# Two-layer graph kernel: spacer instructions, place of the weight-range reduction on the pool queue, and slot guard of the first-layer binarise step

A Trainium2 kernel in raw Bass, reviewed for correctness before it was run.

## The reference

~~~python
import numpy as np
import jax
import jax.numpy as jnp
def _softmax(x, axis=-1):
    return jax.nn.softmax(x, axis=axis)
def _gelu(x):
    return jax.nn.gelu(x, approximate=True)
def _silu(x):
    return jax.nn.silu(x)
def _sigmoid(x):
    return jax.nn.sigmoid(x)
def _layernorm(x, axis=-1, eps=1e-05):
    m = jnp.mean(x, axis=axis, keepdims=True)
    v = jnp.var(x, axis=axis, keepdims=True)
    return (x - m) / jnp.sqrt(v + eps)
def _scatter_add(tgt, idx, src, axis=0):
    return tgt.at[idx].add(src)
def _segment_sum(src, seg, n):
    return jax.ops.segment_sum(src, seg, n)
kernel_name = 'mk_adj_resnorm_d2_adj_r2_883d06'
def setup_inputs(seed: int=0):
    np.random.seed(seed)
    _w = jnp.asarray
    def _rec_inputs():
        import jax
        import jax.numpy as jnp
        _gk = jax.random.key(seed)
        x = -0.0002928 + 1 * jax.random.normal(jax.random.fold_in(_gk, 1), (4096, 128), jnp.float32)
        _a = jax.random.bernoulli(jax.random.fold_in(_gk, 2), 0.000488281, (4096, 4096))
        _a = jnp.logical_or(_a, jnp.swapaxes(_a, -1, -2))
        _a = jnp.logical_or(_a, jnp.eye(4096, dtype=bool))
        adj = _a.astype(jnp.int32)
        return (x, adj)
    x, adj = _rec_inputs()
    def _L0_gnn_setup():
        import jax, jax.numpy as jnp
        import numpy as np
        N = 8192
        D = 128
        key = jax.random.key(seed)
        k1, k2, k3, k4 = jax.random.split(key, 4)
        x = jax.random.normal(k1, (N, D), dtype=jnp.float32)
        adj = jax.random.randint(k2, (N, N), 0, 2, dtype=jnp.int32)
        W = jax.random.normal(k3, (D, D), dtype=jnp.float32) * 0.05
        b = jax.random.normal(k4, (D,), dtype=jnp.float32) * 0.05
        return {'x': x, 'adj': adj, 'W': W, 'b': b}
    _L0_gnn_all = _L0_gnn_setup()
    _L0_gnn_in = {k: v for k, v in _L0_gnn_all.items() if k in ('W', 'b')}
    del _L0_gnn_all
    def _L1_gnn_setup():
        import jax, jax.numpy as jnp
        import numpy as np
        ALPHA = 0.2
        NEG_INF = -9000000000000000.0
        N, F_IN, F_OUT = (4096, 128, 128)
        key = jax.random.key(seed)
        k_h, k_adj, k_W, k_a = jax.random.split(key, 4)
        h = jax.random.normal(k_h, (N, F_IN), dtype=jnp.float32)
        adj = jax.random.randint(k_adj, (N, N), 0, 2, dtype=jnp.int32)
        gain = 1.414
        limit_W = gain * np.sqrt(6.0 / (F_IN + F_OUT))
        W = jax.random.uniform(k_W, (F_IN, F_OUT), dtype=jnp.float32, minval=-limit_W, maxval=limit_W)
        limit_a = gain * np.sqrt(6.0 / (2 * F_OUT + 1))
        a = jax.random.uniform(k_a, (2 * F_OUT, 1), dtype=jnp.float32, minval=-limit_a, maxval=limit_a)
        return {'h': h, 'adj': adj, 'W': W, 'a': a}
    _L1_gnn_all = _L1_gnn_setup()
    _L1_gnn_in = {k: v for k, v in _L1_gnn_all.items() if k in ('W', 'a')}
    del _L1_gnn_all
    return {'x': x, 'adj': adj, 'L0_gnn_W': _L0_gnn_in['W'], 'L0_gnn_b': _L0_gnn_in['b'], 'L1_gnn_W': _L1_gnn_in['W'], 'L1_gnn_a': _L1_gnn_in['a']}
def reference(x, adj, L0_gnn_W, L0_gnn_b, L1_gnn_W, L1_gnn_a):
    import jax
    import jax.numpy as jnp
    def _L0_gnn_ref(x, adj, W, b):
        import jax, jax.numpy as jnp
        import numpy as np
        N = 8192
        D = 128
        a = (adj == 1).astype(x.dtype)
        deg = jnp.sum(a, axis=1, keepdims=True)
        agg = jnp.einsum('ij,jf->if', a, x) / deg
        return agg @ W.T + b
    def _L1_gnn_ref(h, adj, W, a):
        import jax, jax.numpy as jnp
        import numpy as np
        ALPHA = 0.2
        NEG_INF = -9000000000000000.0
        N, F_IN, F_OUT = (4096, 128, 128)
        Wh = h @ W
        a1, a2 = (a[:F_OUT, 0], a[F_OUT:, 0])
        f1 = Wh @ a1
        f2 = Wh @ a2
        e = jax.nn.leaky_relu(f1[:, None] + f2[None, :], negative_slope=ALPHA)
        e = jnp.where(adj > 0, e, NEG_INF)
        attention = jax.nn.softmax(e, axis=1)
        h_prime = attention @ Wh
        return jax.nn.elu(h_prime)
    x = _layernorm(x + _L0_gnn_ref(x, adj, L0_gnn_W, L0_gnn_b), axis=-1)
    x = _layernorm(x + _L1_gnn_ref(x, adj, L1_gnn_W, L1_gnn_a), axis=-1)
    return x
_drawn_inputs = setup_inputs
def setup_inputs(seed=0):
    import zlib
    import numpy as np
    out = dict(_drawn_inputs(seed))
    spreads = {}
    factors = {}
    for name, (base, spread) in spreads.items():
        noise = np.random.default_rng([zlib.crc32(name.encode()), seed]).standard_normal(out[name].shape)
        drawn = base * np.exp(spread * noise) if base else spread * noise
        out[name] = jnp.asarray(drawn.astype(out[name].dtype))
    for name, factor in factors.items():
        out[name] = (out[name] * factor).astype(out[name].dtype)
    return out
~~~

## The kernel before

This version deadlocked:

~~~text
DeadlockException: Deadlock detected!
simulate(): machine quiescent with 65 timeline(s) still parked — deadlock:
  core 0 I-1375: parked on DeviceAcquire { device: Engine { engine: PE, component: WAIT_STAGE }, role: OTHER, parts: DeviceParts { mask: 65535, mode: 0 } }
  core 0 I-1375: parked on SemWait { wait: SyncWait { sync_type: semaphore, id: 117, ant_name: Some("x_parts_ready"), wait_mode: sem_ge_imm, wait_value: Some(1), wait_reg: None }, receive_overhead_ns: 29 }
  core 0 I-1376: parked on DeviceAcquire { device: Engine { engine: PE, component: WAIT_STAGE }, role: OTHER, parts: DeviceParts { mask: 65535, mode: 0 } }
  core 0 I-1377: parked on DeviceAcquire { device: Engine { engine: PE, component: WAIT_STAGE }, role: OTHER, parts: DeviceParts { mask: 65535, mode: 0 } }
  core 0 I-1378: parked on DeviceAcquire { device: Engine { engine: PE, component: WAIT_STAGE }, role: OTHER, parts: DeviceParts { mask: 65535, mode: 0 } }
  core 0 I-1379: parked on DeviceAcquire { device: Engine { engine: PE, component: WAIT_STAGE }, role: OTHER, parts: DeviceParts { mask: 65535, mode: 0 } }
  core 0 I-1380: parked on DeviceAcquire { device: Engine { engine: PE, component: WAIT_STAGE }, role: OTHER, parts: DeviceParts { mask: 65535, mode: 0 } }
  core 0 I-1381: parked on DeviceAcquire { device: Engine { engine: PE, component: WAIT_STAGE }, role: OTHER, parts: DeviceParts { mask: 65535, mode: 0 } }
[cut]
~~~

~~~python
from contextlib import ExitStack
import concourse.bass as bass
from concourse import mybir
ALU = mybir.AluOpType
ACT = mybir.ActivationFunctionType
AX = mybir.AxisListType
F32, BF16, F16 = mybir.dt.float32, mybir.dt.bfloat16, mybir.dt.float16
I32, I8 = mybir.dt.int32, mybir.dt.int8
P = 128
N = 4096
F = 128
NT = N // P
GI = 512
NG = N // GI
IT = GI // P
CJ = 2
NC = NT // CJ
SLOTS = 4
XW = 3 * F + 1
HW = F + 1
VW = 2 * HW
RING = 4
EPS = 1e-5
ALPHA = 0.2
EXP_BITS = 0x7F800000
MAN_BITS = 0x007FFFFF
BITS_64 = 0x42800000
def build(nc, x_tiles, adj_tiles, w0t, b0, w1, w1t, a_cols, out_tiles):
    ctx = ExitStack()
    with ctx:
        def sb(name, shape, dt):
            return ctx.enter_context(nc.sbuf_tensor(name, shape, dt))
        def sem(name):
            return ctx.enter_context(nc.semaphore(name))
        x1_dram = nc.dram_tensor("x1_scratch", [NG, P, IT * F], F32, kind="Internal").ap()
        f1_dram = nc.dram_tensor("f1_scratch", [NG, 1, GI], F32, kind="Internal").ap()
        v_dram = nc.dram_tensor("v_scratch", [NG, P, IT * 2 * VW], F16, kind="Internal").ap()
        mask = sb("mask", [P, NG, NT * GI], I8)
        first_arena = sb("first_arena", [P, NT * XW + SLOTS * CJ * GI * 2], BF16)
        second_arena = sb("second_arena", [P, 10304], BF16)
        xparts = first_arena[:, 0:NT * XW].rearrange("p (t c) -> p t c", t=NT)
        adj_in = first_arena[:, NT * XW:].bitcast(I32).rearrange("p (s c) -> p s c", s=SLOTS)
        a01 = second_arena[:, 0:SLOTS * CJ * GI].rearrange("p (s c) -> p s c", s=SLOTS)
        mid_at = SLOTS * CJ * GI
        def mid(n, width=IT * F):
            return second_arena[:, mid_at + 1032 * n:mid_at + 1032 * n + 2 * width].bitcast(F32)
        node = mid(0)
        node_t = mid(1)
        x_res = mid(2)
        wh = mid(3, IT * HW).rearrange("p (t c) -> p t c", t=IT)
        v_new = second_arena[:, mid_at + 4 * 1032:mid_at + 6 * 1032].bitcast(F16).rearrange(
            "p (t k c) -> p t k c", t=IT, k=2)
        x_all = mask[:, NG - 1, :].bitcast(F32).rearrange("p (t c) -> p t c", t=NT)
        x_rest = mask[:, NG - 2, :].bitcast(F32).rearrange("p (t c) -> p t c", t=NT)
        v_all = first_arena[:, 0:NT * 2 * VW].bitcast(F16).rearrange("p (t k c) -> p t k c", t=NT, k=2)
        y_code = second_arena[:, 0:RING * GI].rearrange("p (s c) -> p s c", s=RING)
        n_pos = second_arena[:, RING * GI:2 * RING * GI].rearrange("p (s c) -> p s c", s=RING)
        n_neg = second_arena[:, 2 * RING * GI:3 * RING * GI].rearrange("p (s c) -> p s c", s=RING)
        f1_rows = second_arena[:, 3 * RING * GI:3 * RING * GI + 4 * GI].bitcast(F32)
        x1_back = sb("x1_back", [P, IT * F], F32)
        pos_sum = sb("pos_sum", [P, IT, VW], F32)
        both = pos_sum
        joined = sb("joined", [P, IT, HW], F32)
        h = sb("h", [P, IT * F], F32)
        h_exp = sb("h_exp", [P, IT * F], F32)
        ident = sb("ident", [P, P], F32)
        w0t_sb = sb("w0t_sb", [P, F], F32)
        w1_sb = sb("w1_sb", [P, F + 2], F32)
        w1t_sb = sb("w1t_sb", [P, F], F32)
        a_sb = sb("a_sb", [P, 2], F32)
        b_rows = sb("b_rows", [P, F], F32)
        wa_wide = sb("wa_wide", [P, P], F32)
        w_lim = sb("w_lim", [P, 4], F32)
        w_pow = sb("w_pow", [P, 1], F32)
        w_inv = sb("w_inv", [P, 1], F32)
        half = sb("half", [P, 1], F32)
        minus_half = sb("minus_half", [P, IT], F32)
        rdeg = sb("rdeg", [P, IT], F32)
        stats = sb("stats", [P, IT, 6], F32)
        moments = sb("moments", [P, IT, 2], F32)
        vare = sb("vare", [P, IT], F32)
        rstd = sb("rstd", [P, IT], F32)
        rden = sb("rden", [P, IT], F32)
        f_cols = sb("f_cols", [P, NT, 2], F32)
        thr = sb("thr", [P, NT], F32)
        weight = sb("weight", [P, NT, 2], F32)
        mant = sb("mant", [P, NT, 2], F32)
        scale = sb("scale", [P, NT, 2], F32)
        neg_scale = sb("neg_scale", [P, NT], F32)
        row_arg = sb("row_arg", [P, 2, NT], F32)
        row_fac = sb("row_fac", [P, 2, NT], F32)
        f1_out = sb("f1_out", [1, GI], F32)
        acc = ctx.enter_context(nc.psum_tensor("acc", [P, 8, 512], F32))
        sums = acc[:, 0:IT, :]
        agg_t_ps = acc[:, 4, :]
        lin_ps = acc[:, 5, :]
        x1_t_ps = acc[:, 6, :]
        wh_ps = acc[:, 6:8, 0:2 * (F + 2)].rearrange("p b (t c) -> p b t c", t=2)
        f1_ps = acc[:, 4, :]
        wa_ps = acc[:, 5, 0:2]
        w_landed = sem("w_landed")
        x_landed = sem("x_landed")
        adj_landed = [sem(f"adj_landed{i}") for i in range(SLOTS)]
        xres_landed = sem("xres_landed")
        ident_ready = sem("ident_ready")
        consts_ready = sem("consts_ready")
        w_max_ready = sem("w_max_ready")
        w_all_ready = sem("w_all_ready")
        w_step = sem("w_step")
        wa_ready = sem("wa_ready")
        weights_ready = sem("weights_ready")
        x_hi_ready = sem("x_hi_ready")
        x_rest_ready = sem("x_rest_ready")
        x_mid_ready = sem("x_mid_ready")
        x_parts_ready = sem("x_parts_ready")
        a01_ready = sem("a01_ready")
        mask_ready = sem("mask_ready")
        chunk_used = sem("chunk_used")
        sums_ready = sem("sums_ready")
        sums_read = sem("sums_read")
        rdeg_ready = sem("rdeg_ready")
        agg_t_ready = sem("agg_t_ready")
        agg_t_copied = sem("agg_t_copied")
        lin_ready = sem("lin_ready")
        xb_ready = sem("xb_ready")
        y_ready = sem("y_ready")
        stats_ready = sem("stats_ready")
        moments_ready = sem("moments_ready")
        pool_step = sem("pool_step")
        rstd_ready = sem("rstd_ready")
        x1_ready = sem("x1_ready")
        x1_stored = sem("x1_stored")
        x1_t_ready = sem("x1_t_ready")
        x1_t_copied = sem("x1_t_copied")
        wh_ready = sem("wh_ready")
        f_copied = sem("f_copied")
        wh_copied = sem("wh_copied")
        f1_copied = sem("f1_copied")
        f1_stored = sem("f1_stored")
        weight_ready = sem("weight_ready")
        mant_ready = sem("mant_ready")
        v_hi_ready = sem("v_hi_ready")
        v_lo_ready = sem("v_lo_ready")
        v_stored = sem("v_stored")
        v_landed = sem("v_landed")
        f1_landed = [sem("f1_landed_even"), sem("f1_landed_odd")]
        row_arg_ready = sem("row_arg_ready")
        row_fac_ready = sem("row_fac_ready")
        code_ready = sem("code_ready")
        pos_ready = sem("pos_ready")
        neg_ready = sem("neg_ready")
        tile_used = sem("tile_used")
        acc_ready = sem("acc_ready")
        pos_read = sem("pos_read")
        acc_read = sem("acc_read")
        joined_ready = sem("joined_ready")
        rden_ready = sem("rden_ready")
        neg_part_ready = sem("neg_part_ready")
        exp_ready = sem("exp_ready")
        x1_back_landed = sem("x1_back_landed")
        res_ready = sem("res_ready")
        stats2_ready = sem("stats2_ready")
        moments2_ready = sem("moments2_ready")
        normed = sem("normed")
        out_landed = sem("out_landed")
        block = ctx.enter_context(nc.Block())
        @block.sync
        def _(sp):
            def load_chunks(g, first=False):
                for c in range(NC):
                    s = c % SLOTS
                    if not (first and c < SLOTS):
                        sp.wait_ge(a01_ready, g * NC + (c - SLOTS + 1))
                        sp.wait_ge(mask_ready, g * NC + (c - SLOTS + 1))
                    sp.dma_start(adj_in[:, s, :],
                                 adj_tiles[bass.ds(g, 1), :, c * CJ * GI:(c + 1) * CJ * GI].rearrange(
                                     "g p n -> (g p) n")).then_inc(adj_landed[s], 16)
            QX = NT // 4
            sp.dma_start(x_all[:, 0:QX, :], x_tiles[:, 0:QX, :]).then_inc(x_landed, 16)
            for c in range(SLOTS):
                sp.dma_start(adj_in[:, c, :], adj_tiles[0, :, c * CJ * GI:(c + 1) * CJ * GI]).then_inc(
                    adj_landed[c], 16)
            for c in range(SLOTS, NC):
                sp.wait_ge(a01_ready, c - SLOTS + 1)
                sp.wait_ge(mask_ready, c - SLOTS + 1)
                sp.dma_start(adj_in[:, c % SLOTS, :], adj_tiles[0, :, c * CJ * GI:(c + 1) * CJ * GI]).then_inc(
                    adj_landed[c % SLOTS], 16)
            with sp.Fori(1, NG) as g:
                load_chunks(g)
            sp.wait_ge(chunk_used, NG * NC)
            sp.wait_ge(a01_ready, NG * NC)
            sp.wait_ge(mask_ready, NG * NC)
            for g in range(NG):
                sp.wait_ge(v_stored, 16 * (g + 1))
                if g == NG - 1:
                    sp.wait_ge(x1_stored, 16 * NG)
                    sp.wait_ge(f1_stored, 16 * NG)
                    for k in range(2):
                        sp.dma_start(f1_rows[:, k * GI:(k + 1) * GI],
                                     f1_dram[k].to_broadcast([P, GI])).then_inc(f1_landed[k], 16)
                sp.dma_start(v_all[:, g * IT:(g + 1) * IT, :, :].rearrange("p t k c -> p (t k c)"),
                             v_dram[g]).then_inc(v_landed, 16)
            with sp.Fori(0, NG // 2 - 1) as k:
                for odd in range(2):
                    sp.wait_ge(code_ready, (k * 2 + (odd + 1)) * NT)
                    sp.dma_start(f1_rows[:, odd * GI:(odd + 1) * GI],
                                 f1_dram[bass.ds(k * 2 + (2 + odd), 1)].rearrange("g a n -> (g a) n")
                                 .to_broadcast([P, GI])).then_inc(f1_landed[odd], 16)
        @block.gpsimd
        def _(pool):
            def alone():
                pool.wait_ge(ident_ready, 1)
            nc.gpsimd.memset(ident[:], 1.0).then_inc(ident_ready, 1)
            pool.wait_ge(ident_ready, 1)
            nc.gpsimd.affine_select(out=ident[:], in_=ident[:], compare_op=ALU.is_equal, fill=0.0, base=0,
                                    pattern=[[-1, P]], channel_multiplier=1).then_inc(ident_ready, 1)
            nc.gpsimd.memset(minus_half[:], -0.5).then_inc(consts_ready, 1)
            nc.gpsimd.memset(wh[:, :, F:HW], 1.0).then_inc(consts_ready, 1)
            pool.wait_ge(w_max_ready, 1)
            nc.gpsimd.partition_all_reduce(w_lim[:, 3:4], w_lim[:, 2:3], P, bass.bass_isa.ReduceOp.max).then_inc(
                w_all_ready, 1)
            for k in range(NG):
                t = slice(k * IT, (k + 1) * IT)
                pool.wait_ge(x_hi_ready, k + 1)
                nc.gpsimd.tensor_tensor(x_rest[:, t, :], x_all[:, t, :], xparts[:, t, 0:F],
                                        ALU.subtract).then_inc(x_rest_ready, 1)
                pool.wait_ge(x_mid_ready, k + 1)
                nc.gpsimd.tensor_tensor(xparts[:, t, 2 * F:3 * F], x_rest[:, t, :], xparts[:, t, F:2 * F],
                                        ALU.subtract).then_inc(x_parts_ready, 1)
            def rsqrt(n_moments, done, step):
                pool.wait_ge(n_moments[0], n_moments[1])
                alone()
                nc.gpsimd.tensor_scalar(vare[:], moments[:, :, 1], EPS, 0.0, ALU.add, ALU.add).then_inc(pool_step, 1)
                pool.wait_ge(pool_step, step)
                nc.gpsimd.tensor_tensor(rstd[:], vare[:], minus_half[:], ALU.pow).then_inc(done, 1)
            def first_layer_rows(g):
                pool.dma_start(x_res, x_tiles[:, bass.ds(g * IT, IT), :].rearrange("p t c -> p (t c)")).then_inc(
                    xres_landed, 16)
                pool.wait_ge(xres_landed, g * 16 + 16)
                for t in range(IT):
                    last = nc.gpsimd.tensor_tensor(x_res[:, t * F:(t + 1) * F], x_res[:, t * F:(t + 1) * F],
                                                   b_rows[:], ALU.add)
                last.then_inc(xb_ready, 1)
                rsqrt((moments_ready, g * IT + IT), rstd_ready, g + 1)
                pool.wait_ge(x1_ready, g * IT + IT)
                pool.dma_start(x1_dram[bass.ds(g, 1)].rearrange("g p n -> (g p) n"), node).then_inc(x1_stored, 16)
                pool.wait_ge(f1_copied, g + 1)
                pool.dma_start(f1_dram[bass.ds(g, 1)].rearrange("g a n -> (g a) n"), f1_out[:]).then_inc(
                    f1_stored, 16)
                pool.wait_ge(v_lo_ready, g * 2 * IT + 2 * IT)
                pool.dma_start(v_dram[bass.ds(g, 1)].rearrange("g p n -> (g p) n"),
                               v_new.rearrange("p t k c -> p (t k c)")).then_inc(v_stored, 16)
            pool.wait_ge(w_landed, 16 * 5)
            with pool.Fori(0, NG) as g:
                first_layer_rows(g)
            with pool.Fori(0, NG) as g:
                pool.wait_ge(v_stored, 16 * NG)
                pool.wait_ge(x1_stored, 16 * NG)
                pool.dma_start(x1_back[:], x1_dram[bass.ds(g, 1)].rearrange("g p n -> (g p) n")).then_inc(
                    x1_back_landed, 16)
                base = g * 5 + NG
                pool.wait_ge(acc_read, g * IT + IT)
                nc.gpsimd.tensor_tensor(joined[:], both[:, :, 0:HW], both[:, :, HW:VW], ALU.add).then_inc(
                    joined_ready, 1)
                pool.wait_ge(rden_ready, g + 1)
                alone()
                for t in range(IT):
                    last = nc.gpsimd.tensor_scalar(h[:, t * F:(t + 1) * F], joined[:, t, 0:F], rden[:, t:t + 1],
                                                   w_pow[:], ALU.mult, ALU.mult)
                last.then_inc(pool_step, 1)
                pool.wait_ge(pool_step, base + 1)
                alone()
                nc.gpsimd.tensor_scalar(h_exp[:], h[:], 0.0, 0.0, ALU.min, ALU.add).then_inc(neg_part_ready, 1)
                nc.gpsimd.tensor_scalar(h[:], h[:], 0.0, -1.0, ALU.max, ALU.add).then_inc(pool_step, 1)
                pool.wait_ge(pool_step, base + 2)
                pool.wait_ge(x1_back_landed, g * 16 + 16)
                nc.gpsimd.tensor_tensor(h[:], h[:], x1_back[:], ALU.add).then_inc(pool_step, 1)
                pool.wait_ge(pool_step, base + 3)
                pool.wait_ge(exp_ready, g + 1)
                nc.gpsimd.tensor_tensor(h[:], h[:], h_exp[:], ALU.add).then_inc(res_ready, 1)
                pool.wait_ge(moments2_ready, g * IT + IT)
                alone()
                nc.gpsimd.tensor_scalar(vare[:], moments[:, :, 1], EPS, 0.0, ALU.add, ALU.add).then_inc(pool_step, 1)
                pool.wait_ge(pool_step, base + 4)
                nc.gpsimd.tensor_tensor(rstd[:], vare[:], minus_half[:], ALU.pow).then_inc(pool_step, 1)
                pool.wait_ge(pool_step, base + 5)
                alone()
                for t in range(IT):
                    last = nc.gpsimd.tensor_scalar(h[:, t * F:(t + 1) * F], h[:, t * F:(t + 1) * F],
                                                   moments[:, t, 0:1], rstd[:, t:t + 1], ALU.subtract, ALU.mult)
                last.then_inc(normed, 1)
                pool.wait_ge(normed, g + 1)
                pool.dma_start(out_tiles[:, bass.ds(g * IT, IT), :].rearrange("p t c -> p (t c)"), h[:]).then_inc(
                    out_landed, 16)
                pool.wait_ge(out_landed, g * 16 + 16)
        @block.scalar
        def _(act):
            act.dma_start(w1_sb[:, 0:F], w1).then_inc(w_landed, 16)
            act.dma_start(w1t_sb[:], w1t).then_inc(w_landed, 16)
            act.dma_start(w0t_sb[:], w0t).then_inc(w_landed, 16)
            act.dma_start(a_sb[:], a_cols).then_inc(w_landed, 16)
            act.dma_start(b_rows[:], b0.to_broadcast([P, F])).then_inc(w_landed, 16)
            QX = NT // 4
            for q in range(1, 4):
                act.dma_start(x_all[:, q * QX:(q + 1) * QX, :], x_tiles[:, q * QX:(q + 1) * QX, :]).then_inc(
                    x_landed, 16)
            def keep_mask(g, c, lap):
                act.wait_ge(adj_landed[c % SLOTS], lap)
                nc.scalar.activation(mask[:, bass.ds(g, 1), c * CJ * GI:(c + 1) * CJ * GI].rearrange(
                    "p g n -> p (g n)"), adj_in[:, c % SLOTS, :], ACT.Sign, bias=half[:], scale=1.0).then_inc(
                        mask_ready, 1)
            def weights_of_nodes(g):
                act.wait_ge(f_copied, g + 1)
                nc.scalar.activation(weight[:, bass.ds(g * IT, IT), 0:1], f_cols[:, bass.ds(g * IT, IT), 1:2],
                                     ACT.Exp)
                nc.scalar.activation(weight[:, bass.ds(g * IT, IT), 1:2], f_cols[:, bass.ds(g * IT, IT), 1:2],
                                     ACT.Exp, scale=ALPHA).then_inc(weight_ready, 1)
                act.wait_ge(mant_ready, g + 1)
                act.wait_ge(wh_copied, g + 1)
            def high_parts(g, first=False):
                if not first:
                    act.wait_ge(v_stored, g * 16)
                for t in range(IT):
                    for k in range(2):
                        nc.scalar.activation(v_new[:, t, k, 0:HW], wh[:, t, :], ACT.Copy,
                                             scale=mant[:, bass.ds(g * IT + t, 1), k:k + 1].rearrange(
                                                 "p t k -> p (t k)")).then_inc(v_hi_ready, 1)
            act.wait_ge(consts_ready, 3)
            for c in range(NC):
                keep_mask(0, c, 16 * (c // SLOTS + 1))
            laps = NC // SLOTS
            def group(g, first=False):
                for c in range(NC):
                    keep_mask(g, c, g * 16 * laps + 16 * (c // SLOTS + 1))
                weights_of_nodes(g - 1)
                high_parts(g - 1, first)
            act.wait_ge(x_parts_ready, NG)
            group(1, True)
            with act.Fori(2, NG) as g:
                group(g)
            weights_of_nodes(NG - 1)
            high_parts(NG - 1)
            act.wait_ge(row_arg_ready, 1)
            nc.scalar.activation(row_fac[:], row_arg[:], ACT.Exp).then_inc(row_fac_ready, 1)
            act.wait_ge(row_fac_ready, 1)
            def positive_tile(g, jt, s):
                act.wait_ge(code_ready, g * NT + (jt + 1))
                if not (isinstance(g, int) and g == 0 and isinstance(jt, int)):
                    act.wait_ge(tile_used, g * NT + (jt - (RING - 1)))
                nc.scalar.activation(n_pos[:, s, :], y_code[:, s, :], ACT.Relu,
                                     bias=neg_scale[:, bass.ds(jt, 1)],
                                     scale=scale[:, bass.ds(jt, 1), 0:1].rearrange("p t k -> p (t k)")).then_inc(
                                         pos_ready, 1)
            def read_positive(g, first=False):
                for t in range(IT):
                    if t < IT - 1:
                        act.wait_ge(acc_ready, g * (IT - 1) + (t + 1))
                    else:
                        act.wait_ge(tile_used, g * NT + NT)
                    if not first:
                        act.wait_ge(joined_ready, g)
                    nc.scalar.activation(pos_sum[:, t, :], acc[:, 2 * t, 0:VW], ACT.Copy,
                                         scale=row_fac[:, 0, bass.ds(g * IT + t, 1)]).then_inc(pos_read, 1)
            def elu_exp(g):
                act.wait_ge(neg_part_ready, g + 1)
                nc.scalar.activation(h_exp[:], h_exp[:], ACT.Exp).then_inc(exp_ready, 1)
            def quads(g, q0, q1):
                with act.Fori(q0, q1) as q:
                    for s in range(RING):
                        positive_tile(g, q * RING + s, s)
            def group1(g, tail=True, first=False):
                for s in range(2):
                    positive_tile(g, s, s)
                if tail:
                    read_positive(g - 1, first)
                for s in range(2, RING):
                    positive_tile(g, s, s)
                quads(g, 1, 4)
                if tail:
                    elu_exp(g - 1)
                quads(g, 4, NT // RING)
            group1(0, tail=False)
            group1(1, first=True)
            with act.Fori(2, NG) as g:
                group1(g)
            read_positive(NG - 1)
            elu_exp(NG - 1)
        @block.tensor
        def _(pe):
            pe.wait_ge(w_landed, 16 * 5)
            nc.tensor.matmul(wa_ps, w1t_sb[:], a_sb[:], start=True, stop=True).then_inc(wa_ready, 1)
            def chunk(g, c):
                pe.wait_ge(a01_ready, g * NC + (c + 1))
                if isinstance(g, int) and c % 2 == 0:
                    pe.wait_ge(x_parts_ready, c // 2 + 1)
                for j in range(CJ):
                    jt = c * CJ + j
                    for t in range(IT):
                        if jt == 0 and not (isinstance(g, int)):
                            pe.wait_ge(sums_read, g * IT + (t - IT + 1))
                        mm = nc.tensor.matmul(sums[:, t, 0:XW],
                                              a01[:, c % SLOTS, j * GI + t * P:j * GI + (t + 1) * P],
                                              xparts[:, jt, :], start=(jt == 0), stop=(jt == NT - 1))
                        if j == CJ - 1 and t == IT - 1:
                            mm.then_inc(chunk_used, 1)
                        elif jt == NT - 1:
                            mm.then_inc(sums_ready, 1)
            def turn_sums(g):
                pe.wait_ge(sums_read, g * IT + IT)
                for t in range(IT):
                    mm = nc.tensor.transpose(agg_t_ps[:, t * P:(t + 1) * P], node[:, t * F:(t + 1) * F], ident[:])
                mm.then_inc(agg_t_ready, 1)
            def linear(g):
                pe.wait_ge(agg_t_copied, g + 1)
                for t in range(IT):
                    mm = nc.tensor.matmul(lin_ps[:, t * F:(t + 1) * F], node_t[:, t * P:(t + 1) * P], w0t_sb[:],
                                          start=True, stop=True)
                mm.then_inc(lin_ready, 1)
            def turn_x1(g):
                pe.wait_ge(x1_ready, g * IT + IT)
                for t in range(IT):
                    mm = nc.tensor.transpose(x1_t_ps[:, t * P:(t + 1) * P], node[:, t * F:(t + 1) * F], ident[:])
                mm.then_inc(x1_t_ready, 1)
            def project(g):
                pe.wait_ge(x1_t_copied, g + 1)
                for t in range(IT):
                    nc.tensor.matmul(wh_ps[:, t // 2, t % 2, :], node_t[:, t * P:(t + 1) * P], w1_sb[:],
                                     start=True, stop=True)
                nc.tensor.matmul(f1_ps, wa_wide[:], node_t, start=True, stop=True).then_inc(wh_ready, 1)
            pe.wait_ge(ident_ready, 2)
            def run_chunks(g, c0, c1):
                for c in range(c0, c1):
                    chunk(g, c)
            def group(g):
                run_chunks(g, 0, 4)
                turn_sums(g - 1)
                run_chunks(g, 4, 7)
                linear(g - 1)
                run_chunks(g, 7, 11)
                turn_x1(g - 1)
                run_chunks(g, 11, 14)
                project(g - 1)
                run_chunks(g, 14, NC)
            run_chunks(0, 0, NC)
            pe.wait_ge(weights_ready, 1)
            with pe.Fori(1, NG) as g:
                group(g)
            turn_sums(NG - 1)
            linear(NG - 1)
            turn_x1(NG - 1)
            project(NG - 1)
            def tile(g, jt, s, start, stop):
                pe.wait_ge(pos_ready, g * NT + (jt + 1))
                pe.wait_ge(neg_ready, g * NT + (jt + 1))
                for t in range(IT):
                    if start and not isinstance(g, int):
                        pe.wait_ge(acc_read, g * IT + (t + 1 - IT))
                    for k, tiles in enumerate((n_pos, n_neg)):
                        mm = nc.tensor.matmul(acc[:, 2 * t + k, 0:VW], tiles[:, s, t * P:(t + 1) * P],
                                              v_all[:, bass.ds(jt, 1), k, :].rearrange("p t c -> p (t c)"),
                                              start=start, stop=stop)
                    if t == IT - 1:
                        mm.then_inc(tile_used, 1)
                    elif stop:
                        mm.then_inc(acc_ready, 1)
            def group1(g):
                if isinstance(g, int):
                    pe.wait_ge(v_landed, 16 * NG)
                for s in range(RING):
                    tile(g, s, s, s == 0, False)
                with pe.Fori(1, NT // RING - 1) as q:
                    for s in range(RING):
                        tile(g, q * RING + s, s, False, False)
                for s in range(RING):
                    tile(g, NT - RING + s, s, False, s == RING - 1)
            pe.wait_ge(wh_copied, NG)
            pe.wait_ge(f1_copied, NG)
            group1(0)
            with pe.Fori(1, NG) as g:
                group1(g)
        @block.vector
        def _(dve):
            def alone():
                dve.wait_ge(w_landed, 16)
            nc.vector.memset(half[:], -0.5).then_inc(consts_ready, 1)
            nc.vector.memset(xparts[:, :, 3 * F:XW], 1.0).then_inc(w_step, 1)
            for k in range(NG):
                t = slice(k * IT, (k + 1) * IT)
                dve.wait_ge(x_landed, 64)
                nc.vector.tensor_copy(xparts[:, t, 0:F], x_all[:, t, :]).then_inc(x_hi_ready, 1)
            def binarise(g, c, lap):
                s = c % SLOTS
                dve.wait_ge(adj_landed[s], lap)
                if not (isinstance(g, int) and c < SLOTS):
                    dve.wait_ge(chunk_used, g * NC + (c - SLOTS + 1))
                nc.vector.tensor_scalar(a01[:, s, :], adj_in[:, s, :], 1.0, None, ALU.is_equal).then_inc(a01_ready, 1)
            def middle_part(k):
                t = slice(k * IT, (k + 1) * IT)
                dve.wait_ge(x_rest_ready, k + 1)
                nc.vector.tensor_copy(xparts[:, t, F:2 * F], x_rest[:, t, :]).then_inc(x_mid_ready, 1)
            for c in range(NC):
                binarise(0, c, 16 * (c // SLOTS + 1))
                if c % 2 == 0:
                    middle_part(c // 2)
            dve.wait_ge(w_landed, 16 * 5)
            nc.vector.tensor_reduce(w_lim[:, 0:1], w1_sb[:, 0:F], AX.X, ALU.max).then_inc(w_step, 1)
            nc.vector.tensor_reduce(w_lim[:, 1:2], w1_sb[:, 0:F], AX.X, ALU.min).then_inc(w_step, 1)
            dve.wait_ge(w_step, 3)
            nc.vector.scalar_tensor_tensor(w_lim[:, 2:3], w_lim[:, 1:2], -1.0, w_lim[:, 0:1], ALU.mult,
                                           ALU.max).then_inc(w_max_ready, 1)
            dve.wait_ge(w_all_ready, 1)
            nc.vector.tensor_scalar(w_lim[:, 2:3], w_lim[:, 3:4], 1e-30, 1e37, ALU.max, ALU.min).then_inc(w_step, 1)
            dve.wait_ge(w_step, 4)
            nc.vector.tensor_scalar(w_pow[:].bitcast(I32), w_lim[:, 2:3].bitcast(I32), EXP_BITS, None,
                                    ALU.bitwise_and).then_inc(w_step, 1)
            dve.wait_ge(w_step, 5)
            nc.vector.reciprocal(w_inv[:], w_pow[:]).then_inc(w_step, 1)
            dve.wait_ge(w_step, 6)
            nc.vector.tensor_scalar(w1_sb[:, 0:F], w1_sb[:, 0:F], w_inv[:], None, ALU.mult).then_inc(w_step, 1)
            dve.wait_ge(wa_ready, 1)
            nc.vector.tensor_copy(w1_sb[:, F:F + 2], wa_ps).then_inc(w_step, 1)
            dve.wait_ge(w_step, 8)
            nc.vector.tensor_copy(wa_wide[:], w1_sb[:, F:F + 1].to_broadcast([P, P])).then_inc(weights_ready, 1)
            laps = NC // SLOTS
            def read_sums(g, first=False):
                if not first:
                    dve.wait_ge(x1_stored, g * 16)
                for t in range(IT):
                    if t < IT - 1:
                        dve.wait_ge(sums_ready, g * (IT - 1) + (t + 1))
                    else:
                        dve.wait_ge(chunk_used, g * NC + NC)
                    nc.vector.reciprocal(rdeg[:, t:t + 1], sums[:, t, 3 * F:XW])
                    nc.vector.tensor_reduce(node[:, t * F:(t + 1) * F],
                                            sums[:, t, 0:3 * F].rearrange("p (k f) -> p f k", k=3),
                                            AX.X, ALU.add).then_inc(sums_read, 1)
            def copy_sums_t(g):
                dve.wait_ge(agg_t_ready, g + 1)
                nc.vector.tensor_copy(node_t, agg_t_ps).then_inc(agg_t_copied, 1)
            def residual(g):
                dve.wait_ge(lin_ready, g + 1)
                dve.wait_ge(xb_ready, g + 1)
                for t in range(IT):
                    f = slice(t * F, (t + 1) * F)
                    nc.vector.scalar_tensor_tensor(node[:, f], lin_ps[:, f], rdeg[:, t:t + 1], x_res[:, f],
                                                   ALU.mult, ALU.add).then_inc(y_ready, 1)
                for t in range(IT):
                    dve.wait_ge(y_ready, g * IT + (t + 1))
                    nc.vector.bn_stats(stats[:, t, :], node[:, t * F:(t + 1) * F]).then_inc(stats_ready, 1)
                for t in range(IT):
                    dve.wait_ge(stats_ready, g * IT + (t + 1))
                    alone()
                    nc.vector.bn_aggr(moments[:, t, :], stats[:, t, :]).then_inc(moments_ready, 1)
            def normalise(g):
                dve.wait_ge(rstd_ready, g + 1)
                for t in range(IT):
                    f = slice(t * F, (t + 1) * F)
                    nc.vector.tensor_scalar(node[:, f], node[:, f], moments[:, t, 0:1], rstd[:, t:t + 1],
                                            ALU.subtract, ALU.mult).then_inc(x1_ready, 1)
            def copy_x1_t(g):
                dve.wait_ge(x1_t_ready, g + 1)
                nc.vector.tensor_copy(node_t, x1_t_ps).then_inc(x1_t_copied, 1)
            def take_projections(g, first=False):
                dve.wait_ge(wh_ready, g + 1)
                fc = f_cols[:, bass.ds(g * IT, IT), :]
                nc.vector.tensor_copy(fc.rearrange("p (b t) c -> p b t c", b=2), wh_ps[:, :, :, F:F + 2]).then_inc(
                    f_copied, 1)
                nc.vector.tensor_copy(wh[:, :, 0:F].rearrange("p (b t) c -> p b t c", b=2),
                                      wh_ps[:, :, :, 0:F]).then_inc(wh_copied, 1)
                if not first:
                    dve.wait_ge(f1_stored, g * 16)
                nc.vector.tensor_copy(f1_out[:], f1_ps[0:1, :]).then_inc(f1_copied, 1)
                dve.wait_ge(f_copied, g + 1)
                nc.vector.tensor_scalar(thr[:, bass.ds(g * IT, IT)],
                                        f_cols[:, bass.ds(g * IT, IT), 1:2].rearrange("p t k -> p (t k)"),
                                        -1.0, None, ALU.mult)
                dve.wait_ge(weight_ready, g + 1)
                wt = weight[:, bass.ds(g * IT, IT), :].bitcast(I32)
                nc.vector.tensor_scalar(scale[:, bass.ds(g * IT, IT), :].bitcast(I32), wt, EXP_BITS, None,
                                        ALU.bitwise_and)
                nc.vector.tensor_scalar(mant[:, bass.ds(g * IT, IT), :].bitcast(I32), wt, MAN_BITS, BITS_64,
                                        ALU.bitwise_and, ALU.bitwise_or).then_inc(mant_ready, 1)
            def low_parts(g):
                for t in range(IT):
                    for k in range(2):
                        dve.wait_ge(v_hi_ready, g * 2 * IT + (2 * t + k + 1))
                        nc.vector.scalar_tensor_tensor(
                            v_new[:, t, k, HW:VW], wh[:, t, :],
                            mant[:, bass.ds(g * IT + t, 1), k:k + 1].rearrange("p t k -> p (t k)"),
                            v_new[:, t, k, 0:HW], ALU.mult, ALU.subtract).then_inc(v_lo_ready, 1)
            def group(g, first=False):
                def run(c0, c1):
                    for c in range(c0, c1):
                        binarise(g, c, g * 16 * laps + 16 * (c // SLOTS + 1))
                run(0, 2)
                read_sums(g - 1, first)
                run(2, 6)
                copy_sums_t(g - 1)
                run(6, 9)
                residual(g - 1)
                run(9, 11)
                normalise(g - 1)
                run(11, 13)
                copy_x1_t(g - 1)
                run(13, NC)
                take_projections(g - 1, first)
                low_parts(g - 1)
            group(1, True)
            with dve.Fori(2, NG) as g:
                group(g)
            L = NG - 1
            read_sums(L)
            copy_sums_t(L)
            residual(L)
            normalise(L)
            copy_x1_t(L)
            take_projections(L)
            low_parts(L)
            nc.vector.tensor_scalar(row_arg[:, 0, :], f_cols[:, :, 0], 0.0, 1.0 - ALPHA, ALU.min, ALU.mult)
            nc.vector.tensor_scalar(row_arg[:, 1, :], f_cols[:, :, 0], 0.0, ALPHA - 1.0, ALU.max,
                                    ALU.mult).then_inc(row_arg_ready, 1)
            nc.vector.tensor_scalar(neg_scale[:], scale[:, :, 0], -1.0, None, ALU.mult).then_inc(w_step, 1)
            dve.wait_ge(w_step, 9)
            dve.wait_ge(row_arg_ready, 1)
            dve.wait_ge(v_stored, 16 * NG)
            def code_tile(g, odd, jt, s):
                if not (isinstance(g, int) and g == 0 and isinstance(jt, int)):
                    dve.wait_ge(pos_ready, g * NT + (jt - (RING - 1)))
                nc.vector.scalar_tensor_tensor(
                    y_code[:, s, :], f1_rows[:, odd * GI:(odd + 1) * GI], thr[:, bass.ds(jt, 1)],
                    mask[:, bass.ds(g, 1), bass.ds(jt * GI, GI)].rearrange("p g n -> p (g n)"),
                    ALU.is_ge, ALU.add).then_inc(code_ready, 1)
            def negative_tile(g, jt, s):
                if not (isinstance(g, int) and g == 0 and isinstance(jt, int)):
                    dve.wait_ge(tile_used, g * NT + (jt - (RING - 1)))
                dve.wait_ge(code_ready, g * NT + (jt + 1))
                nc.vector.tensor_scalar(n_neg[:, s, :], y_code[:, s, :], 1.0,
                                        scale[:, bass.ds(jt, 1), 1:2].rearrange("p t k -> p (t k)"),
                                        ALU.is_equal, ALU.mult).then_inc(neg_ready, 1)
            def read_both(g):
                for t in range(IT):
                    dve.wait_ge(pos_read, g * IT + (t + 1))
                    nc.vector.scalar_tensor_tensor(both[:, t, :], acc[:, 2 * t + 1, 0:VW],
                                                   row_fac[:, 1, bass.ds(g * IT + t, 1)], pos_sum[:, t, :],
                                                   ALU.mult, ALU.add).then_inc(acc_read, 1)
            def inverse_denominators(g):
                dve.wait_ge(joined_ready, g + 1)
                nc.vector.reciprocal(rden[:], joined[:, :, F]).then_inc(rden_ready, 1)
            def moments2(g):
                dve.wait_ge(res_ready, g + 1)
                for t in range(IT):
                    nc.vector.bn_stats(stats[:, t, :], h[:, t * F:(t + 1) * F]).then_inc(stats2_ready, 1)
                for t in range(IT):
                    dve.wait_ge(stats2_ready, g * IT + (t + 1))
                    alone()
                    nc.vector.bn_aggr(moments[:, t, :], stats[:, t, :]).then_inc(moments2_ready, 1)
            def run(g, odd, jts, slots):
                pending = None
                for jt, s in zip(jts, slots):
                    code_tile(g, odd, jt, s)
                    if pending:
                        negative_tile(g, *pending)
                    pending = (jt, s)
                negative_tile(g, *pending)
            def quads(g, odd, q0, q1):
                with dve.Fori(q0, q1) as q:
                    run(g, odd, [q * RING + s for s in range(RING)], range(RING))
            def group1(g, odd, tail=True):
                run(g, odd, range(2), range(2))
                if tail:
                    read_both(g - 1)
                run(g, odd, range(2, RING), range(2, RING))
                quads(g, odd, 1, 3)
                if tail:
                    inverse_denominators(g - 1)
                quads(g, odd, 3, 6)
                if tail:
                    moments2(g - 1)
                quads(g, odd, 6, NT // RING)
            dve.wait_ge(row_fac_ready, 1)
            dve.wait_ge(f1_landed[0], 16)
            group1(0, 0, tail=False)
            dve.wait_ge(f1_landed[1], 16)
            group1(1, 1)
            with dve.Fori(1, NG // 2) as k:
                for odd in range(2):
                    dve.wait_ge(f1_landed[odd], k * 16 + 16)
                    group1(k * 2 + odd, odd)
            read_both(NG - 1)
            inverse_denominators(NG - 1)
            moments2(NG - 1)
def kernel(x, adj, L0_gnn_W, L0_gnn_b, L1_gnn_W, L1_gnn_a):
    import numpy as np
    import concourse.bacc as bacc
    from concourse.bass_utils import run_bass_kernel_spmd
    adj_t = np.asarray(adj).T.reshape(NT, P, NG, GI).transpose(2, 1, 0, 3).reshape(NG, P, NT * GI)
    arrays = {
        "x_tiles": np.asarray(x).reshape(NT, P, F).transpose(1, 0, 2),
        "adj_tiles": adj_t,
        "w0t": np.asarray(L0_gnn_W).T,
        "b0": np.asarray(L0_gnn_b).reshape(1, F),
        "w1": np.asarray(L1_gnn_W),
        "w1t": np.asarray(L1_gnn_W).T,
        "a_cols": np.asarray(L1_gnn_a).reshape(2, F).T,
    }
    arrays = {k: np.ascontiguousarray(v) for k, v in arrays.items()}
    nc = bacc.Bacc("TRN2", target_bir_lowering=False, num_devices=1)
    args = [nc.dram_tensor(k, v.shape, mybir.dt.from_np(v.dtype), kind="ExternalInput").ap()
            for k, v in arrays.items()]
    out = nc.dram_tensor("out_tiles", (P, NT, F), F32, kind="ExternalOutput").ap()
    build(nc, *args, out)
    r = run_bass_kernel_spmd(nc, [arrays], core_ids=[0])
    got = r.results[0]["out_tiles"]
    return np.ascontiguousarray(got.transpose(1, 0, 2).reshape(N, F))
~~~

## The change

The change sets out to clear the startup deadlock by letting the pool engine split x into its three bf16 parts before it waits for the weight maximum. The vector engine produces that maximum only after its first sweep of adjacency chunks. `binarise` now skips the wait for a free `a01` slot only in group 0, so group 1 also waits for the tensor engine. The spacer `alone()` becomes an increment of a private semaphore instead of a wait on a semaphore with other uses: `ident_ready` on the pool engine, `w_landed`, which DMAs raise, on the vector engine.

~~~diff
--- before.py
+++ after.py
@@ -97,8 +97,9 @@
         x1_t_ps = acc[:, 6, :]
         wh_ps = acc[:, 6:8, 0:2 * (F + 2)].rearrange("p b (t c) -> p b t c", t=2)
         f1_ps = acc[:, 4, :]
         wa_ps = acc[:, 5, 0:2]
+        held_vector, held_pool = sem("held_vector"), sem("held_pool")
         w_landed = sem("w_landed")
         x_landed = sem("x_landed")
         adj_landed = [sem(f"adj_landed{i}") for i in range(SLOTS)]
         xres_landed = sem("xres_landed")
@@ -208,26 +209,26 @@
                                  .to_broadcast([P, GI])).then_inc(f1_landed[odd], 16)
         @block.gpsimd
         def _(pool):
             def alone():
-                pool.wait_ge(ident_ready, 1)
+                pool.sem_inc(held_pool, 1)
             nc.gpsimd.memset(ident[:], 1.0).then_inc(ident_ready, 1)
             pool.wait_ge(ident_ready, 1)
             nc.gpsimd.affine_select(out=ident[:], in_=ident[:], compare_op=ALU.is_equal, fill=0.0, base=0,
                                     pattern=[[-1, P]], channel_multiplier=1).then_inc(ident_ready, 1)
             nc.gpsimd.memset(minus_half[:], -0.5).then_inc(consts_ready, 1)
             nc.gpsimd.memset(wh[:, :, F:HW], 1.0).then_inc(consts_ready, 1)
-            pool.wait_ge(w_max_ready, 1)
-            nc.gpsimd.partition_all_reduce(w_lim[:, 3:4], w_lim[:, 2:3], P, bass.bass_isa.ReduceOp.max).then_inc(
-                w_all_ready, 1)
             for k in range(NG):
                 t = slice(k * IT, (k + 1) * IT)
                 pool.wait_ge(x_hi_ready, k + 1)
                 nc.gpsimd.tensor_tensor(x_rest[:, t, :], x_all[:, t, :], xparts[:, t, 0:F],
                                         ALU.subtract).then_inc(x_rest_ready, 1)
                 pool.wait_ge(x_mid_ready, k + 1)
                 nc.gpsimd.tensor_tensor(xparts[:, t, 2 * F:3 * F], x_rest[:, t, :], xparts[:, t, F:2 * F],
                                         ALU.subtract).then_inc(x_parts_ready, 1)
+            pool.wait_ge(w_max_ready, 1)
+            nc.gpsimd.partition_all_reduce(w_lim[:, 3:4], w_lim[:, 2:3], P, bass.bass_isa.ReduceOp.max).then_inc(
+                w_all_ready, 1)
             def rsqrt(n_moments, done, step):
                 pool.wait_ge(n_moments[0], n_moments[1])
                 alone()
                 nc.gpsimd.tensor_scalar(vare[:], moments[:, :, 1], EPS, 0.0, ALU.add, ALU.add).then_inc(pool_step, 1)
@@ -480,9 +481,9 @@
                 group1(g)
         @block.vector
         def _(dve):
             def alone():
-                dve.wait_ge(w_landed, 16)
+                dve.sem_inc(held_vector, 1)
             nc.vector.memset(half[:], -0.5).then_inc(consts_ready, 1)
             nc.vector.memset(xparts[:, :, 3 * F:XW], 1.0).then_inc(w_step, 1)
             for k in range(NG):
                 t = slice(k * IT, (k + 1) * IT)
@@ -490,9 +491,9 @@
                 nc.vector.tensor_copy(xparts[:, t, 0:F], x_all[:, t, :]).then_inc(x_hi_ready, 1)
             def binarise(g, c, lap):
                 s = c % SLOTS
                 dve.wait_ge(adj_landed[s], lap)
-                if not (isinstance(g, int) and c < SLOTS):
+                if not (isinstance(g, int) and g == 0 and c < SLOTS):
                     dve.wait_ge(chunk_used, g * NC + (c - SLOTS + 1))
                 nc.vector.tensor_scalar(a01[:, s, :], adj_in[:, s, :], 1.0, None, ALU.is_equal).then_inc(a01_ready, 1)
             def middle_part(k):
                 t = slice(k * IT, (k + 1) * IT)
~~~

## The check

The check is the build for the chip, then a run in the instruction-level simulator with its race detector on. The run must end, and the outputs must be finite and agree with the reference within bounds. The ways it can end:

A. it passes
B. a data race: two accesses to the same memory (SBUF, PSUM or DRAM) that nothing orders, a PSUM bank conflict among them
C. a semaphore race: a wait that different increments can meet, or an increment or clear that is not ordered with a wait and can change what the wait sees
D. deadlock or hang: instructions wait on each other for ever, whether the build finds the cycle, the simulator stops, or the run times out
E. NaN or inf turns up in an output or on the way
F. wrong values: finite, but they differ from the reference by more than the check allows
G. a read of memory that was never written or still holds another tile's data, or an access out of bounds
H. the build refuses the kernel: no space, an operand or instruction that the hardware rules do not allow, or a check of the builder such as low-precision accumulation
I. the chip stops the program with an error

## The review, before the run

**Startup order.** The old cycle was: pool waits `w_max_ready`, DVE reaches it only after `binarise(0, 4)`, that waits `chunk_used`, and PE waits `x_parts_ready` from pool.
- Pool now runs the x loop first. Round k needs `x_hi_ready >= k+1`, whose copies DVE issues up front, and `x_mid_ready >= k+1`, which comes from `middle_part(k)` after `binarise(0, 2k)`.
- `binarise(0, c)` needs chunk c-4. With c=8 that is chunk 4, needing x part 2, which is done at c=4. c=15 needs chunk 11 (part 5, done at c=10).
- `w_max_ready`, `w_all_ready` and `weights_ready` then follow in a line. PE needs `weights_ready` only after group 0.

**`a01` slots.** Group 1 with c=0 now waits `chunk_used >= 13`, meaning chunk 12 of group 0, the last user of slot 0. The symbolic trips give `g*16+c-3`, which is right.

**`adj_in`.** SP waits for both `a01_ready` and `mask_ready` at c-3 before refilling. Each `adj_landed[s]` has one DMA in flight, and the laps match at 64 per group.

**`alone()`.** `held_vector` and `held_pool` have no waiter, so no wait can be met wrongly. The real wait still precedes the spacer on the same queue. Every remaining wait on `w_landed` is 80, the total.

**Other shared semaphores.** `x_landed` is waited at 64 and `consts_ready` at 3, both totals. `w_step` reaches 9 and is waited at 9. `pool_step` is 8 after layer one, then five per trip against `base = g*5+NG`.

**x staged inside `mask`.** `x_all` and `x_rest` lie in groups 7 and 6. ACT waits `x_parts_ready >= NG` before group 1, so all readers are done.

**Layer-one buffers.**
- `node` is rewritten after `x1_stored >= g*16`, `f1_out` after `f1_stored`, and `v_new` after `v_stored`.
- `node_t` is guarded by `agg_t_ready` and `x1_t_ready`.
- The `rdeg` writes precede the `sums_read` increments, which return to DVE through PE's `agg_t_ready`.

**PSUM.**
- The sums use banks 0–3, one accumulation group each, and restart only after `sums_read`.
- Bank 4 holds `agg_t_ps` and `f1_ps`. `turn_sums` waits for `sums_read`, which DVE raises after copying the previous `f1_ps`.
- Bank 5 is safe through `agg_t_copied`, banks 6–7 through `x1_ready` and `x1_t_copied`.
- In layer two each of the eight banks has one group. The next start waits `acc_read`, which itself follows `pos_read`. The Trainium skill's PSUM page forbids two engines in one bank and quadrant at once; these waits keep them apart.

**Arena reuse.**
- `v_all` loads wait for all 128 chunks, binarises and masks.
- `n_neg` covers `node`, which the last x1 store reads. DVE waits `f1_landed[0]`, and SP issues that DMA only after `x1_stored >= 128`.
- `f1_rows` covers `x_res` and `wh`; the final `v_stored` orders it after their readers.

**Layer-two rings.** `y_code` waits `pos_ready >= g*32+jt-3`. `n_pos` and `n_neg` wait `tile_used` at the same offset. The remaining `y_code` reuse is `negative_tile`'s read before a later `code_tile`'s write, both on DVE; the `code_ready` waits of the `negative_tile` calls in between cover that read. The `f1_rows` refills wait for (2k+odd+1)*32 codes. ACT's pause in `elu_exp` needs only `rden_ready`, which DVE raises after tile 11, so there is no cycle.

**Numerics.** Three bf16 parts carry x. Code 2 selects the positive branch and 1 the negative. The factor 64 in `mant` cancels in the quotient. f16 magnitudes stay near 7000. `w_pow` restores the weight scaling.

**Space.** SBUF use is unchanged and already built. Two more semaphores follow an id range near 175, under the 256 in the skill's overview page.

**Least trust.** Everything after the old deadlock point had not been exercised in that run, and `sem_inc` as a spacer between a wait and an instruction is new. The traced dependencies nevertheless close.

Chances: A 0.66, B 0.11, C 0.06, D 0.05, E 0.01, F 0.04, G 0.02, H 0.04, I 0.01

Forecast: A

## The result

The version passed the check.

## Why

**Startup.** In the earlier version's pool block, `pool.wait_ge(w_max_ready, 1)` stood before the loop that raises `x_rest_ready` and `x_parts_ready`. In the vector block, `middle_part(0)` follows `binarise(0, 0)`, and the instruction that raises `w_max_ready` comes after the whole sixteen-chunk loop. In the tensor block, `x_parts_ready` is awaited before the first chunk's matmuls.

By the code, pool therefore waited for a maximum that DVE could not reach. DVE waited for `x_rest_ready >= 1`, which pool had not issued. PE waited behind both; the printed deadlock shows it parked on `x_parts_ready` with value 1.

The change moves pool's wait for the maximum and `partition_all_reduce` after the x loop. Pool round k then needs `x_hi_ready >= k + 1`, from copies that DVE issues first, and `x_mid_ready >= k + 1`, from `middle_part(k)` after `binarise(0, 2k)`.

The slot waits fit this order. `binarise(0, 8)` needs `chunk_used >= 5`, so chunk 4 must be done, which needs `x_parts_ready >= 3`. The middle copy for that part was issued at c = 4. `binarise(0, 15)` needs chunk 11 and thus part 5, whose middle copy came at c = 10.

**`a01` in group 1.** `group(1, True)` passes an integer g. The old guard `isinstance(g, int) and c < SLOTS` skipped the first four slot waits there as well. The added `g == 0` makes `binarise(1, 0)` wait for `chunk_used >= 13`, so chunk 12, the last user of slot 0, has been read. Without it, the load's waits on `a01_ready` and `mask_ready` say nothing of PE, and at c = 0 and c = 1 DVE could overwrite a tile still being multiplied. The writes at c = 2 and c = 3 come after `read_sums(0)`, which already waits for all sixteen chunks of group 0. That outcome is not run: the earlier version stopped first.

**Spacers.** `held_vector` and `held_pool` are only incremented. No wait reads them, so they add no ambiguous wait. The real wait still stands before each spacer, for example `dve.wait_ge(stats_ready, g * IT + (t + 1))`. The old vector spacer waited for 16 on `w_landed`, which five DMAs raise. The Trainium skill's DMA page says transfers in flight on one semaphore can fill each other's counts. Whether the detector would have objected is not run.

**Memory used twice.**
- `x_all` and `x_rest` lie in mask groups 7 and 6. `act.wait_ge(x_parts_ready, NG)` before group 1 closes their readers.
- `v_all` covers `xparts` and part of `adj_in`. SP first waits for `chunk_used`, `a01_ready` and `mask_ready` at 128.
- `n_neg` covers `node`. DVE waits for `f1_landed[0]`, and SP issues that DMA after `x1_stored` reaches 128.

**PSUM.** Layer one restarts a sums bank only after `sums_read`. Layer two restarts one only after `acc_read`, which follows `pos_read`.

**Not settled.** The three edits were run together, so no run shows what each is worth alone. Only the order on the pool queue is tied to a printed failure. The pass gives no error margin, and whether the spacers are needed at all is not run.

## On a chip

The pass leaves open whether the `sem_inc` spacers do anything on silicon: the skill's VectorE page says an instruction handled by the sequencer alone does not count when the engine decides whether the next one is held. The match with the reference also depends on `Exp`, which the skill's ScalarE page measures as up to 165 ULP off on the chip for inputs in [1, 2). No chip run is shown.

## The review in hindsight

The forecast was right. The deciding step was following the new startup order with numbers, c = 8 against chunk 4 and c = 15 against chunk 11, together with `chunk_used >= 13` for group 1.

One step named a dependency cycle that was in the old code, but not the stop that came first: "DVE reaches it only after `binarise(0, 4)`, that waits `chunk_used`". The slot wait is not where DVE stopped. The loop calls `middle_part(c // 2)` at c = 0, and that waits for `x_rest_ready >= 1`, which pool raised only after `w_max_ready`. So DVE stopped before `binarise(0, 1)`, in a two-engine cycle with pool; in that stall PE was a victim, not a link. The repair breaks both cycles, so the forecast did not suffer.

For the new guard the review gave the counts and slot 0's last user. It did not say that the old guard left group 1's first two slot writes, those before `read_sums(0)`, unordered with PE's reads, which is the reason that edit matters.

## What to carry to other kernels

When a wait is moved to break a deadlock, list each engine's instructions in code order and find the first wait that cannot pass; the engine printed as parked may only be downstream. Then count the new order through the tightest ring slot. A guard that skips a wait for integer trip numbers should be checked against every peeled trip, not just trip 0. A deadlock hides whatever lies beyond it, so the later ordering has to be traced afresh.
